# A change to a kernel

A Trainium2 kernel in raw Bass. Each change is traced through the code before it is run; then its result is given, and at the end why.

## The inputs

From the reference program:

~~~python
kernel_name = 'mk_adaln_attn_ffn_d1_seqx_r4_5e171e'
~~~

The reference program's inputs, by name, type and shape:

~~~text
x: float32 [64, 64, 512]
itok_B_1_198: int32 [64]
itok_Bx257_0_4111: int32 [64, 257]
itok_B_37_3939: int32 [64]
L0_cond_weights: float32 [200, 64, 64]
L0_attn_A_log: float32 [512, 16]
L0_attn_D: float32 [512]
L0_attn_x_proj_w: float32 [160, 512]
L0_attn_dt_proj_w: float32 [512, 128]
L0_attn_dt_proj_b: float32 [512]
L0_cond2_Wq: float32 [512, 512]
L0_cond2_Wk: float32 [256, 512]
L0_cond2_Wv: float32 [256, 512]
L0_cond2_Wo: float32 [512, 512]
L0_cond2_q_norm_scale: float32 [64]
L0_cond2_k_norm_scale: float32 [64]
L0_cond2_k_blocks: float32 [4112, 4, 16, 64]
L0_cond2_v_blocks: float32 [4112, 4, 16, 64]
L0_ffn_w_r: float32 [512]
L0_ffn_b_r: float32 []
L0_ffn_w1: float32 [512, 2048]
L0_ffn_b1: float32 [2048]
L0_ffn_w2: float32 [2048, 512]
L0_ffn_b2: float32 [512]
~~~

## The kernel

This version passes the check below. Parts that the changes do not touch are left out, as marked.

~~~python
from contextlib import ExitStack
import numpy as np
import concourse.bass as bass
from concourse import mybir
F32 = mybir.dt.float32
I32 = mybir.dt.int32
ALU = mybir.AluOpType
ACT = mybir.ActivationFunctionType
AX = mybir.AxisListType
P = 128
B, T, D = 64, 64, 512
NTOK = B * T
NCH = D // P
NST = 16
TILE = 512
NT = NTOK // TILE
BT = TILE // T
GRP = 128
NG = NTOK // GRP
H, G, HD = 8, 4, 64
HALF = HD // 2
BLOCK, WINDOW, NBLK = 16, 256, 257
NROW = B // 4 * NBLK * BLOCK
QW = H * HD + H
KV = 2 * G * HD
SCALE = 256.0 ** -0.5
EPS = 1e-6
NBUF = 8
NCONST = 11
NSLOT = 21
SC = 7
KC = SC * BLOCK
NKC = NSLOT // SC
NKEY = NSLOT * BLOCK
NKV = 8
NWS = 6
NWC = NWS // 2
SEL = T // 2
DF = 4 * D
NF = DF // P
NEG = -1.0e30
FAR = 1.0e6
MAGIC = 12582912.0
TWO_PI = (6.28125, 1.9340515136718750e-03, 1.2556659146e-06)
def wait(eng, sem, value, mark=None):
# ... lines 46 to 48 left out
    if mark and not isinstance(value, int):
# ... lines 50 to 56 stand in the diff
        def sem(name):
            return ctx.enter_context(nc.semaphore(name))
        psum = ctx.enter_context(nc.psum_tensor("scan_psum", [P, 8, 512], F32))
# ... lines 60 to 62 left out
        ident = sb("ident", [P, P])
# ... lines 64 to 70 left out
        bc = [sb(f"bc{i}", [P, 4, 2, TILE]) for i in range(2)]
        u = [sb(f"u{i}", [P, NCH, TILE]) for i in range(2)]
        delta = [sb(f"delta{i}", [P, NCH, TILE]) for i in range(2)]
        du = [sb(f"du{c}", [P, TILE]) for c in range(NCH)]
# ... lines 75 to 84 stand in the diff
        drg = sb("drg", [P, GRP])
# ... lines 86 to 103 left out
        len_i = sb("len_i", [P, NG], I32)
# ... lines 105 to 107 left out
        inv = sb("inv", [P, HALF])
        w_idx = sb("w_idx", [P, NG], I32)
        w_now = [sb(f"w_now{i}", [P, 1], I32) for i in range(2)]
# ... lines 111 to 116 stand in the diff
        rope_ok, zero_ok, zpair_ok = sem("rope_ok"), sem("zero_ok"), sem("zpair_ok")
# ... lines 118 to 131 left out
        dve_z, dve_dl, dve_ks, dve_kt = sem("dve_z"), sem("dve_dl"), sem("dve_ks"), sem("dve_kt")
# ... lines 133 to 138 stand in the diff
                s = 4 * t + q if isinstance(t, int) else None
# ... lines 140 to 164 left out
        def _(sp):
# ... lines 166 to 173 left out
            for dst, src in ((w_x, A["w_x"]), (w_dt, A["w_dt"]), (dt_bias, A["dt_bias"]), (a_log, A["a_log"]),
                             (skip_d, A["skip_d"]), (ident, A["ident"])):
                sp.dma_start(dst[:], src).then_inc(s_const, 16)
            sp.dma_start(inv[:], A["inv_freq"].partition_broadcast(P)).then_inc(s_const, 16)
            for h in range(2):
                rows = slice(64 * h, 64 * h + 64)
# ... lines 180 to 185 stand in the diff
                        wait(sp, st_bc[i], 16 * (t + 1), sp_mark)
                wait(sp, pool_hc, 16 * (4 * t + q - 1), sp_mark)
                sp.dma_start(bc[q % 2][:].rearrange("p a b c -> p (a b) c"),
# ... lines 189 to 193 left out
            def store_x1(t, c):
                wait(sp, act_y, 4 * t + c + 1, sp_mark)
                sp.dma_start(S["x1"][c][:, bass.ds(t * TILE, TILE)], x1[c][:]).then_inc(st_x1[c], 16)
            def quarter(t, h, q, parts):
                s = 4 * t + q
# ... lines 199 to 204 stand in the diff
                    load_xt(t + 1, 1)
# ... lines 206 to 220 left out
                if isinstance(t, int) and t == -1 and q == 0:
                    sp.dma_start(w_qkv[:], A["w_qkv"]).then_inc(s_qkvw, 16)
                if parts.fourth:
                    wait(sp, pool_k, 5 * (g_kv(t, q) + 1), sp_mark)
                    sp.dma_start(S["kv_new"][bass.ds(g_kv(t, q) * GRP, GRP), :], kvg[(q + 1) % 2][:]
                                 ).then_inc(st_kv[(q + 1) % 2], 16)
# ... lines 227 to 232 stand in the diff
            sp.wait_ge(rope_ok, 1)
            sp.dma_start(S["cos"], cos[:]).then_inc(st_rope, 16)
            sp.dma_start(S["sin"], sin[:]).then_inc(st_rope, 16)
# ... lines 236 to 242 left out
        def _(pool):
# ... lines 244 to 250 left out
            def keys(g, p):
# ... lines 252 to 256 left out
                for i in range(2):
                    pool.tensor_tensor(k_rot[:, :, HALF * i:HALF * i + HALF],
                                       k_n[:, :, HALF * (1 - i):HALF * (1 - i) + HALF],
                                       k_sin[:, HALF * i:HALF * i + HALF].unsqueeze(1)
                                       .to_broadcast([P, G, HALF]), ALU.mult).then_inc(pool_k, 1)
# ... lines 262 to 264 left out
                pool.tensor_tensor(kvg[p][:, 0:G * HD].rearrange("p (g d) -> p g d", g=G), k_par[:], k_rot[:],
# ... lines 266 to 271 stand in the diff
                        if n == 0:
# ... lines 273 to 279 stand in the diff
                    if n == 10 and parts.fourth:
                        keys(s - 5, (q + 1) % 2)
            for i in range(2):
# ... lines 283 to 288 stand in the diff
        @block.scalar
        def _(act):
            def quarter(t, h, q, parts):
# ... lines 292 to 347 left out
                def take_q():
# ... lines 349 to 352 left out
                    for j in range(H):
                        nc.scalar.activation(sq_junk[:, G + j, :], qk[1][:, HD * j:HD * j + HD], ACT.Square,
                                             accum_out=n_ss[:, G + j:G + j + 1]).then_inc(act_qs, 1)
                if parts.scan and q == 0:
                    act.wait_ge(dve_dl, 4 * (t + 1))
                for n in range(16):
                    if parts.scan:
# ... lines 360 to 366 stand in the diff
# ... lines 367 to 386 left out
                if isinstance(t, int) and t == -1:
# ... lines 388 to 390 left out
                    if q == 1:
                        act.wait_ge(c_sin, 1)
                        nc.scalar.activation(sin[:], rem, ACT.Sin).then_inc(c_a, 1)
# ... lines 394 to 400 stand in the diff
        def _(dve):
            done = [0]
            def link(ins):
                done[0] += 1
                ins.then_inc(c_dve, 1)
                dve.wait_ge(c_dve, done[0])
            dve.wait_ge(s_cond, 16 * 3)
# ... lines 408 to 415 stand in the diff
                    link(nc.vector.tensor_copy(pos_f[:], len_i[:]))
                    link(nc.vector.tensor_scalar(pos_f[:], pos_f[:], part[:, 0:1], None, ALU.add))
                    link(nc.vector.tensor_tensor(ang.rearrange("p (g f) -> p g f", f=HALF),
                                                 pos_f[:].unsqueeze(2).to_broadcast([P, NG, HALF]),
                                                 inv[:].unsqueeze(1).to_broadcast([P, NG, HALF]), ALU.mult))
                quart, shift = ((0.0, 0.0), (0.25, float(np.float32(np.pi / 2))))[which]
                link(nc.vector.tensor_scalar(turns, ang, float(1 / (2 * np.pi)), quart, ALU.mult, ALU.add))
                link(nc.vector.tensor_scalar(turns, turns, MAGIC, None, ALU.add))
                link(nc.vector.tensor_scalar(turns, turns, MAGIC, None, ALU.subtract))
                if which:
                    dve.wait_ge(c_a, 1)
                link(nc.vector.scalar_tensor_tensor(rem, turns, -TWO_PI[0], ang, ALU.mult, ALU.add))
                link(nc.vector.scalar_tensor_tensor(rem, turns, -TWO_PI[1], rem, ALU.mult, ALU.add))
                link(nc.vector.scalar_tensor_tensor(rem, turns, -TWO_PI[2], rem, ALU.mult, ALU.add))
                link(nc.vector.tensor_scalar(rem, rem, shift, 3.1415925, ALU.add, ALU.min))
                nc.vector.tensor_scalar(rem, rem, -3.1415925, None, ALU.max).then_inc(c_sin, 1)
# ... lines 432 to 439 left out
            def quarter(t, h, q, parts):
# ... lines 441 to 499 left out
                for n in range(16):
# ... lines 501 to 513 left out
                    if parts.scan:
# ... lines 515 to 517 left out
# ... lines 518 to 534 stand in the diff
                    g, p = s + 5, (q + 1) % 2
                    pe.wait_ge(ld_xp[p], 16 * (half(t, q + 5) + 1))
# ... lines 537 to 573 left out
                for n in range(16):
# ... lines 575 to 583 left out
                    if parts.scan:
                        c, e = n // 4, 16 * s + n
                        if q == 0 and n % 4 == 0:
                            wait(pe, act_y, 4 * (t - 1) + c + 1)
                            pe.wait_ge(dve_res, 4 * t + c + 1)
# ... lines 589 to 598 stand in the diff
        def sem(name):
            return ctx.enter_context(nc.semaphore(name))
        psum = ctx.enter_context(nc.psum_tensor("attn_psum", [P, 8, 512], F32))
        k_bank = [psum[:, i, 0:NKEY] for i in range(2)]
        q_bank = psum[:, 0, :]
# ... lines 604 to 607 left out
        ident = sb("ident2", [P, P])
        ones = sb("ones", [P, P])
        w_o = sb("w_o", [P, 4, D])
        w_r = sb("w_r", [P, D])
        b_r = sb("b_r", [P, 1])
        q_scale = sb("q_scale", [P, 2, HD])
        one_qs = sb("one_qs", [P, 2, HD])
        cos = sb("cos2", [P, NG * HALF])
        sin = sb("sin2", [P, NG * HALF])
        dist = sb("dist", [P, NKEY])
# ... lines 618 to 658 stand in the diff
# ... lines 659 to 682 left out
# ... lines 683 to 691 stand in the diff
# ... lines 692 to 700 left out
# ... lines 701 to 707 stand in the diff
                last = NG - 1
                self.own = m is None or m <= last
# ... lines 710 to 721 left out
        def unit(u):
# ... lines 723 to 752 stand in the diff
# ... lines 753 to 758 left out
            def store(m, i, h):
                wait(sp, act_xs, 2 * (m + 1), sp_mark)
                sp.dma_start(S["keep"][bass.ds(2 * i + h, 1)].rearrange("o s t -> (o s) t"),
                             keep_t[h][64 * h:64 * h + 64, :]).then_inc(st_keep[h], 16)
# ... lines 763 to 777 stand in the diff
                                 ).then_inc(now_ok, 1)
                pool.tensor_copy(new_now[s][:], idx_new[:, :, bass.ds(b, 1)].rearrange("p c o -> p (c o)")
                                 ).then_inc(now_ok, 1)
                wait(pool, now_ok, 2 * (b + 1), pool_mark)
# ... lines 782 to 804 left out
        def _(act):
# ... lines 806 to 845 left out
            def pair(m, i, j, r, parts):
                h = j % 2
                for k in range(8):
# ... lines 849 to 859 left out
                    if parts.own:
# ... lines 861 to 874 stand in the diff
# ... lines 875 to 878 left out
# ... lines 879 to 946 stand in the diff
                    v.tensor_tensor(out[:].rearrange("p (a f) -> p a f", a=2),
                                    table_[:, bass.ds(m * HALF, HALF)].unsqueeze(1).to_broadcast([P, 2, HALF]),
                                    one_qs[:, j, :].rearrange("p (a f) -> p a f", a=2), ALU.mult).then_inc(dve_qt, 1)
# ... lines 950 to 1008 left out
            def pair(m, i, j, r, parts):
                h = j % 2
                for k in range(8):
# ... lines 1012 to 1015 left out
                    if k < 7 and parts.own:
# ... lines 1017 to 1023 stand in the diff
# ... lines 1024 to 1028 left out
                        if k == 3:
# ... lines 1030 to 1036 stand in the diff
            straight_queries(0)
# ... lines 1038 to 1043 left out
            pairs(dve, pair)
# ... lines 1045 to 1066 stand in the diff
                qv = q_rot[:].rearrange("p h d -> p (h d)")
                for c in range(4):
                    mm = nc.tensor.transpose(q_bank[:, P * c:P * c + P], qv[:, P * c:P * c + P], ident[:])
                mm.then_inc(pe_q, 1)
# ... lines 1071 to 1109 left out
            def project(m, h, part):
                if part == 0:
                    pe.wait_ge(act_o, m + 1)
                    wait(pe, act_xs, 2 * m)
                for c in (2 * part, 2 * part + 1):
                    mm = nc.tensor.matmul(a_bank, o_t[h][:, c, :], w_o[:, c, :], start=(c == 0), stop=(c == 3))
                if part:
                    mm.then_inc(pe_a, 1)
            def router_row(m):
                pe.wait_ge(act_a, m + 1)
                pe.wait_ge(dve_diag, m + 1)
                nc.tensor.matmul(a_bank[:, 0:P], ones[:], r_diag[:], start=True, stop=True).then_inc(pe_row, 1)
# ... lines 1122 to 1128 left out
            def pair(m, i, j, r, parts):
                h = j % 2
                i1, j1 = (i, j + 1) if j < 3 else (i + 1, 0)
                for k in range(8):
# ... lines 1133 to 1145 left out
                    if k > 0 and parts.own:
# ... lines 1147 to 1172 stand in the diff
        def sb(name, shape, dt=F32):
            return ctx.enter_context(nc.sbuf_tensor(name, shape, dt))
        def sem(name):
            return ctx.enter_context(nc.semaphore(name))
        psum = ctx.enter_context(nc.psum_tensor("ffn_psum", [P, 8, 512], F32))
# ... lines 1178 to 1185 stand in the diff
        hid = sb("ffn_hid", [P, NF, TILE])
        y_sb = [sb(f"y_sb{i}", [P, D]) for i in range(2)]
# ... lines 1188 to 1195 stand in the diff
        pe_h, pe_y, pe_s = sem("pe_h"), sem("pe2_y"), sem("pe_s")
        act_h, dve_y, dve_r, sp_mark = sem("act_h"), sem("dve_y"), sem("dve_r"), sem("sp_mark3")
# ... lines 1198 to 1208 stand in the diff
                             ).then_inc(ld_keep[p], 16)
# ... lines 1210 to 1229 left out
            for j in range(2):
# ... lines 1231 to 1237 stand in the diff
                    act.wait_ge(pe_h, k + 1)
# ... lines 1239 to 1243 left out
            with act.Fori(1, NS) as s:
# ... lines 1245 to 1251 stand in the diff
                wait(dve, pe_s, 2 * (n - 1))
                nc.vector.tensor_tensor(y_sb[p][:], y_bank[p], b2[:], ALU.add).then_inc(dve_y, 1)
                for j in range(2):
# ... lines 1255 to 1257 left out
                    nc.vector.tensor_tensor(res[j][:].rearrange("p c t -> p (c t)"), s_bank[j],
                                            x1[j][:].rearrange("p c t -> p (c t)"), ALU.add).then_inc(dve_r, 1)
            for tt in range(NTT):
                tile(0, tt)
            with dve.Fori(1, NS) as s:
                for tt in range(NTT):
# ... lines 1264 to 1270 stand in the diff
                    k = NF * s + f
                    wait(pe, act_h, k - 1)
                    for c in range(NCH):
# ... lines 1274 to 1280 stand in the diff
                        wait(pe, dve_y, n - 1)
                        for f in range(NF):
                            if tt == 0:
                                pe.wait_ge(act_h, NF * s + f + 1)
# ... lines 1285 to 1302 left out
def program(nc, A, out):
    S = {}
    S["x1"] = nc.dram_tensor("x1_scratch", [NCH, P, NTOK], F32).ap()
    S["x1p"] = S["x1"].rearrange("c p t -> p c t")
    S["bc"] = nc.dram_tensor("bc_scratch", [2 * NST, NTOK], F32).ap()
    S["q"] = nc.dram_tensor("q_scratch", [NTOK, QW], F32).ap()
    S["kv_new"] = nc.dram_tensor("kv_scratch", [NTOK, KV], F32).ap()
    S["cos"] = nc.dram_tensor("cos_scratch", [P, NG * HALF], F32).ap()
    S["sin"] = nc.dram_tensor("sin_scratch", [P, NG * HALF], F32).ap()
    S["win"] = nc.dram_tensor("win_scratch", [NSLOT, B], F32).ap()
    S["wid"] = nc.dram_tensor("wid_scratch", [NWC, P], F32).ap()
# ... lines 1314 to 1322 stand in the diff
    x = inp["x"]
    a["x_pairs"] = f(x.reshape(NG, P, D))
# ... lines 1325 to 1359 left out
    half, seq = p // T, p % T
# ... lines 1361 to 1372 left out
    at = np.arange(2 * SEL)
# ... lines 1374 to 1387 left out
~~~

## The check

Each version is built for the chip and then run in the instruction-level simulator with its race detector on. The run must end, and the outputs must be finite and agree with the reference within bounds. A version can fail by a data race, a semaphore race, a deadlock, NaN or inf, wrong values, a read of memory that it has not written, or a refusal by the build. The simulator fills memory that was never written with NaN and refuses most reads of bytes that still belong to an earlier tile. The race detector takes semaphore waits and drains, with what follows from them, as order. Queue order serves between TensorE's matmuls and transposes, except in the row-tile case below; on another engine it does not order a compute instruction's write after an earlier compute instruction's read, whatever the distance. It also counts as data races, when nothing orders them, two engines on one PSUM bank and 32-partition quadrant, reads included; two matmuls from different row tiles of one tiling mode into one bank and quadrant; and two Pool instructions in which different Q7 cores both read or both write the same 16 partitions, the cores being counted from each operand's start partition. A wait on an engine's compute instruction covers its earlier compute instructions. Most reads of SBUF or PSUM bytes last written under another tensor's name are refused, padding included.

## Change 1, to the kernel above

~~~diff
--- before.py
+++ after.py
@@ -50,7 +50,7 @@
         eng.sem_inc(mark, 1)
 def half(t, k):
     return 2 * t + k // 2
-def scan_block(nc, A, S):
+def scan_block(nc, A, S, W):
     with ExitStack() as ctx:
         def sb(name, shape, dt=F32):
             return ctx.enter_context(nc.sbuf_tensor(name, shape, dt))
@@ -75,10 +75,10 @@
         xt_in = [sb(f"xt_in{i}", [P, TILE]) for i in range(2)]
         resid = [sb(f"resid{i}", [P, TILE]) for i in range(2)]
         x1 = [sb(f"x1_{c}", [P, TILE]) for c in range(NCH)]
-        decay = [sb(f"decay{i}", [P, TILE]) for i in range(NBUF)]
+        decay = sb("decay", [P, NBUF, TILE])
         dbu = sb("dbu", [P, 4, TILE])
         hid = sb("hid", [P, NBUF, TILE])
-        hc = [sb(f"hc{i}", [P, TILE]) for i in range(NBUF)]
+        hc = sb("hc", [P, NBUF, TILE])
         x_pair = [sb(f"x_pair{i}", [P, D]) for i in range(2)]
         w_rows = [sb(f"w_rows{i}", [P, HD]) for i in range(2)]
         w_pair = [sb(f"w_pair{i}", [P, 2 * HD]) for i in range(2)]
@@ -111,6 +111,40 @@
         ang, turns, rem = (hid[:, 2 * i:2 * i + 2, :].rearrange("p a b -> p (a b)") for i in range(3))
         cos = sb("cos", [P, NG * HALF])
         sin = sb("sin", [P, NG * HALF])
+        def lay(buf, at, *shape):
+            n = int(np.prod(shape))
+            view = buf[:, at:at + n]
+            if len(shape) == 3:
+                view = view.rearrange("p (a b c) -> p a b c", b=shape[1], c=shape[2])
+            elif len(shape) == 2:
+                view = view.rearrange("p (a b) -> p a b", b=shape[1])
+            return view
+        flat = [decay[:].rearrange("p a b -> p (a b)"), bc[1][:].rearrange("p a b c -> p (a b c)"),
+                hc[:].rearrange("p a b -> p (a b)")]
+        nw = NWC * P
+        placed = lay(flat[0], 0, NWC, SC, KC)
+        all_blk = lay(flat[0], NWC * SC * KC, NSLOT * B)
+        later = lay(flat[1], 0, NWC, nw)
+        beats = lay(flat[1], NWC * nw, NWC, nw)
+        all_wid = lay(flat[1], 2 * NWC * nw, nw)
+        ids, table, junk = (lay(flat[1], (2 * NWC + 1) * nw + i * NBLK, NBLK) for i in range(3))
+        match = lay(flat[2], 0, NWC, NSLOT * B)
+        table_i = sb("table_i", [P, NBLK], I32)
+        lens_i = sb("lens_i", [P, 1 + B], I32)
+        sh_i = sb("sh_i", [P, 1 + B], I32)
+        small = [t[:] for t in x1]
+        lens_f, q_blk, rest, first = (lay(small[0], i * (1 + B), 1 + B) for i in range(4))
+        slots, win = (lay(small[0], 4 * (1 + B) + i * NSLOT, NSLOT) for i in range(2))
+        w_slots, w_slot0, wid = (lay(small[0], 4 * (1 + B) + 2 * NSLOT + i * NWC, NWC) for i in range(3))
+        tau0, tau, cover, alive, token = (lay(small[1], i * NWC * BLOCK, NWC, BLOCK) for i in range(5))
+        off_in, tok0 = (lay(small[1], 5 * NWC * BLOCK + i, 1) for i in range(2))
+        win_t = lay(small[2], 0, B)[0:NSLOT]
+        wid_t = lay(small[2], B, P)[0:NWC]
+        row_blk = lay(small[2], B + P, NKC, B)[0:KC]
+        far = lay(small[3], 0, NKC * B)[0:KC]
+        mask_at, idx_old, idx_new = W["mask_at"], W["idx_old"], W["idx_new"]
+        s_idx, c_idx, c_pe, filled = sem("s_idx"), sem("c_idx"), sem("c_pe"), sem("filled")
+        st_blk, ld_blk, idx_ok = sem("st_blk"), sem("ld_blk"), sem("idx_ok")
         s_cond, s_const, s_qkvw = sem("s_cond"), sem("s_const"), sem("s_qkvw")
         c_a, c_neg, c_dve, c_sin = sem("c_a"), sem("c_neg"), sem("c_dve"), sem("c_sin")
         widx_ok, wnow_ok, wpair_ok = sem("widx_ok"), sem("wnow_ok"), sem("wpair_ok")
@@ -133,6 +167,11 @@
         dve_ms, act_rs, act_qs, dve_qr = sem("dve_ms"), sem("act_rs"), sem("act_qs"), sem("dve_qr")
         pool_hc, pool_k = sem("pool_hc"), sem("pool_k")
         sp_mark, pool_mark = sem("sp_mark"), sem("pool_mark")
+        C_MASK = 12
+        C_IDS = C_MASK + 2 + NSLOT + NWC
+        C_TURNED = C_IDS + 4 + 2
+        C_BEATS = C_TURNED + 2 * NWC
+        C_PLACED = C_BEATS + 1 + SC
         block = ctx.enter_context(nc.Block())
         class Parts:
             def __init__(self, t, q):
@@ -180,6 +219,25 @@
                 sp.dma_start(len_i[rows, :], A["lens_pair"][h].partition_broadcast(64)).then_inc(s_const, 16)
             for i in range(2):
                 sp.dma_start(k_scale[:, i, :], A["k_scale2"][i].partition_broadcast(P)).then_inc(s_const, 16)
+            for dst, src in ((ids, A["ids"]), (w_slot0, A["w_slot0"]), (tau0, A["tau0"]),
+                             (tok0, A["tok0"]), (off_in, A["off_in"]), (later, A["later"])):
+                sp.dma_start(dst, src).then_inc(s_idx, 16)
+            for h in range(2):
+                rows = slice(64 * h, 64 * h + 64)
+                sp.dma_start(table_i[rows, :], A["table"]).then_inc(s_idx, 16)
+                sp.dma_start(lens_i[rows, 0:1], A["lens"]).then_inc(s_idx, 16)
+            sp.dma_start(lens_i[:, 1:1 + B], A["lens_row"].partition_broadcast(P)).then_inc(s_idx, 16)
+            def spread_ids():
+                sp.wait_ge(c_idx, C_TURNED)
+                sp.dma_start(S["win"], win_t).then_inc(st_blk, 16)
+                sp.dma_start(S["wid"], wid_t).then_inc(st_blk, 16)
+                sp.wait_ge(st_blk, 32)
+                by_slot = S["win"].rearrange("(c j) b -> j c b", j=SC)
+                for j in range(SC):
+                    sp.dma_start(row_blk[BLOCK * j:BLOCK * j + BLOCK, :, :], by_slot[j].partition_broadcast(BLOCK)
+                                 ).then_inc(ld_blk, 16)
+                sp.dma_start(all_blk, S["win"].rearrange("s b -> (s b)").partition_broadcast(P)).then_inc(ld_blk, 16)
+                sp.dma_start(all_wid, S["wid"].rearrange("s b -> (s b)").partition_broadcast(P)).then_inc(ld_blk, 16)
             def load_bc(t, q):
                 if q == 0:
                     for i in range(4):
@@ -199,6 +257,8 @@
                 if parts.gather:
                     load_x(s + 6, q % 2)
                 if parts.next_scan:
+                    if isinstance(t, int) and t == 0 and q == 0:
+                        sp.wait_ge(idx_ok, 2)
                     load_bc(t if q < 3 else t + 1, (q + 1) % 4)
                 if q == 3 and parts.next_scan:
                     load_xt(t + 1, 0)
@@ -227,6 +287,8 @@
                 if q == 3 and parts.scan:
                     for c in range(3):
                         store_x1(t, c)
+                if isinstance(t, int) and t == -2:
+                    spread_ids()
             def g_kv(t, q):
                 return 4 * t + q - 5
             quarters(sp, quarter)
@@ -266,6 +328,8 @@
                                    ALU.add).then_inc(pool_k, 1)
             def quarter(t, h, q, parts):
                 s = 4 * t + q
+                if isinstance(t, int) and s == 0:
+                    pool.wait_ge(idx_ok, 2)
                 for n in range(16):
                     if parts.scan:
                         i, e = n % 4, 16 * s + n
@@ -273,7 +337,7 @@
                             pool.wait_ge(ld_bc[q % 2], 16 * (half(t, q) + 1))
                         wait(pool, pe_hc, e + 1 - NBUF)
                         pool.wait_ge(dve_h, e + 1)
-                        pool.tensor_tensor(hc[n % NBUF][:], hid[:, n % NBUF, :], bc[q % 2][:, i, 1, :],
+                        pool.tensor_tensor(hc[:, n % NBUF, :], hid[:, n % NBUF, :], bc[q % 2][:, i, 1, :],
                                            ALU.mult).then_inc(pool_hc, 1)
                     if n == 3 and parts.gather:
                         weights(s + 6, q % 2)
@@ -283,6 +347,7 @@
                 pool.memset(w_pair[i][:], 0.0).then_inc(zpair_ok, 1)
             pool.wait_ge(widx_ok, 1)
             weights(0, 0)
+            pool.memset(placed, 0.0).then_inc(filled, 1)
             quarters(pool, quarter)
             for i in range(2):
                 pool.wait_ge(ld_w[i], 16 * NG // 2)
@@ -360,7 +425,7 @@
                         c, i, e = n // 4, n % 4, 16 * s + n
                         wait(act, dve_h, e + 1 - NBUF)
                         nc.scalar.activation(
-                            decay[n % NBUF].rearrange("p (b t) -> p b t", t=T)[:, :, 1:T],
+                            decay[:, n % NBUF, :].rearrange("p (b t) -> p b t", t=T)[:, :, 1:T],
                             delta[h][:, c, :].rearrange("p (b t) -> p b t", t=T)[:, :, 1:T],
                             ACT.Exp, scale=neg_a[:, NST * c + 4 * q + i:NST * c + 4 * q + i + 1]).then_inc(act_exp, 1)
                     if n == 0 and parts.first:
@@ -394,7 +459,8 @@
                     if q == 2:
                         act.wait_ge(c_sin, 2)
                         nc.scalar.activation(cos[:], rem, ACT.Sin).then_inc(c_a, 1)
-                        act.wait_ge(zero_ok, NBUF + 1)
+                    if q == 3:
+                        act.wait_ge(zero_ok, 2)
             act.wait_ge(zpair_ok, 2)
             quarters(act, quarter)
         @block.vector
@@ -408,8 +474,69 @@
             link(nc.vector.tensor_copy(cond_f[:], cond_i[:]))
             link(nc.vector.tensor_scalar(cond_f[:], cond_f[:], 64.0, part[:, 0:1], ALU.mult, ALU.add))
             nc.vector.tensor_copy(w_idx[:], cond_f[:]).then_inc(widx_ok, 1)
-            for i in range(NBUF):
-                nc.vector.memset(decay[i].rearrange("p (b t) -> p b t", t=T)[:, :, 0:1], 0.0).then_inc(zero_ok, 1)
+            v = nc.vector
+            count = [0]
+            def mark(ins):
+                count[0] += 1
+                ins.then_inc(c_idx, 1)
+            def chained(ins):
+                mark(ins)
+                dve.wait_ge(c_idx, count[0])
+            dve.wait_ge(s_idx, 16 * 11)
+            mark(v.tensor_copy(table, table_i[:]))
+            mark(v.tensor_copy(lens_f, lens_i[:]))
+            chained(v.tensor_scalar(sh_i[:], lens_i[:], 4, None, ALU.arith_shift_right))
+            chained(v.tensor_copy(q_blk, sh_i[:]))
+            chained(v.scalar_tensor_tensor(rest, q_blk, -float(BLOCK), lens_f, ALU.mult, ALU.add))
+            chained(v.tensor_scalar(first, lens_f, -float(WINDOW - 1), 0.0, ALU.add, ALU.max))
+            chained(v.tensor_copy(sh_i[:], first))
+            chained(v.tensor_scalar(sh_i[:], sh_i[:], 4, None, ALU.arith_shift_right))
+            chained(v.tensor_copy(first, sh_i[:]))
+            chained(v.tensor_scalar(first, first, float(NBLK - NSLOT), None, ALU.min))
+            chained(v.scalar_tensor_tensor(mask_at[:], first, float(BLOCK), lens_f, ALU.mult, ALU.subtract))
+            chained(v.tensor_scalar(mask_at[:], mask_at[:], WINDOW / 2 - 0.5, None, ALU.add))
+            assert count[0] == C_MASK
+            mark(v.tensor_scalar(slots, ids[:, 0:NSLOT], first[:, 0:1], None, ALU.add))
+            chained(v.tensor_scalar(w_slots, w_slot0, q_blk[:, 0:1], None, ALU.add))
+            for n in range(NSLOT + NWC):
+                at, to = (slots[:, n:n + 1], win[:, n:n + 1]) if n < NSLOT else \
+                    (w_slots[:, n - NSLOT:n - NSLOT + 1], wid[:, n - NSLOT:n - NSLOT + 1])
+                chained(v.scalar_tensor_tensor(junk, ids, at, table, ALU.is_equal, ALU.mult, accum_out=to))
+            assert count[0] == C_IDS
+            def turned_ids():
+                chained(v.tensor_scalar(tau, tau0, rest[:, 0:1], None, ALU.subtract))
+                chained(v.tensor_scalar(cover, tau, 0.0, None, ALU.is_ge))
+                chained(v.scalar_tensor_tensor(cover.rearrange("p c o -> p (c o)"), tau.rearrange("p c o -> p (c o)"),
+                                            float(T), cover.rearrange("p c o -> p (c o)"), ALU.is_lt, ALU.mult))
+                chained(v.tensor_scalar(token, tau, tok0[:, 0:1], None, ALU.add))
+                dve.wait_ge(c_pe, 1)
+                mark(v.tensor_copy(win_t, y[0][0:NSLOT, 0:B]))
+                mark(v.tensor_copy(wid_t, y[0][0:NWC, P:2 * P]))
+                assert count[0] == C_TURNED
+            def compare_ids():
+                dve.wait_ge(ld_blk, 16 * 9)
+                for c in range(NWC):
+                    mark(v.scalar_tensor_tensor(beats[:, c, :], all_wid, wid[:, c:c + 1], later[:, c, :],
+                                                ALU.is_equal, ALU.mult))
+                    mark(v.tensor_scalar(match[:, c, :], all_blk, wid[:, c:c + 1], None, ALU.is_equal))
+                assert count[0] == C_BEATS
+                v.tensor_scalar(idx_old[:], row_blk, float(BLOCK), off_in[0:KC, 0:1], ALU.mult, ALU.add
+                                ).then_inc(idx_ok, 1)
+            def place_tokens():
+                dve.wait_ge(c_pe, 2)
+                chained(v.scalar_tensor_tensor(alive.rearrange("p c o -> p (c o)"), y[0][:, 0:NWC * BLOCK], 0.5,
+                                            cover.rearrange("p c o -> p (c o)"), ALU.is_lt, ALU.mult))
+                dve.wait_ge(filled, 2)
+                for j in range(SC):
+                    mark(v.tensor_tensor(placed[:, :, j, BLOCK * j:BLOCK * j + BLOCK], alive, token, ALU.mult))
+                assert count[0] == C_PLACED
+            def last_writers():
+                dve.wait_ge(c_pe, 3)
+                winner = y[1][0:KC, 0:NKC * B]
+                chained(v.tensor_scalar(far, winner, 0.5, FAR, ALU.is_lt, ALU.mult))
+                v.scalar_tensor_tensor(idx_new[:].rearrange("p c b -> p (c b)"), winner, -1.0, far, ALU.add, ALU.add
+                                       ).then_inc(idx_ok, 1)
+                v.memset(decay[:].rearrange("p i (b t) -> p (i b) t", t=T)[:, :, 0:1], 0.0).then_inc(zero_ok, 1)
             dve.wait_ge(s_const, 16 * NCONST)
             def tables(which):
                 if which == 0:
@@ -518,17 +645,43 @@
                         dve.wait_ge(act_exp, e + 1)
                         dve.wait_ge(dve_dbu, e + 1)
                         wait(dve, pool_hc, e + 1 - NBUF)
-                        nc.vector.tensor_tensor_scan(hid[:, n % NBUF, :], decay[n % NBUF][:], dbu[:, n % 4, :], 0.0,
+                        nc.vector.tensor_tensor_scan(hid[:, n % NBUF, :], decay[:, n % NBUF, :], dbu[:, n % 4, :], 0.0,
                                                      ALU.mult, ALU.add).then_inc(dve_h, 1)
+                if isinstance(t, int) and t == -2:
+                    turned_ids()
                 if isinstance(t, int) and t == -1:
-                    if q < 2:
-                        tables(q)
+                    if q == 0:
+                        tables(0)
+                        compare_ids()
+                    if q == 1:
+                        tables(1)
+                        place_tokens()
                     if q == 2:
                         scales()
+                        last_writers()
             quarters(dve, quarter)
         @block.tensor
         def _(pe):
             pe.wait_ge(s_const, 16 * NCONST)
+            def turn_ids():
+                pe.wait_ge(c_idx, C_IDS)
+                nc.tensor.matmul(y[0][0:NSLOT, 0:B], win[0:B, :], ident[0:B, 0:B], start=True, stop=True)
+                nc.tensor.matmul(y[0][0:NWC, P:2 * P], wid, ident[:], start=True, stop=True).then_inc(c_pe, 1)
+            def count_later():
+                pe.wait_ge(c_idx, C_BEATS)
+                for c in range(NWC):
+                    for c2 in range(NWC):
+                        mm = nc.tensor.matmul(y[0][:, BLOCK * c:BLOCK * c + BLOCK], beats[:, c2, P * c:P * c + P],
+                                              cover[:, c2, :], start=(c2 == 0), stop=(c2 == NWC - 1))
+                mm.then_inc(c_pe, 1)
+            def take_last():
+                pe.wait_ge(c_idx, C_PLACED)
+                for n in range(SC * NWC):
+                    j, c = n // NWC, n % NWC
+                    mm = nc.tensor.matmul(y[1][0:KC, 0:NKC * B], placed[:, c, j, :],
+                                          match[:, c, :].rearrange("p (c j b) -> p j c b", c=NKC, j=SC)[:, j, :, :],
+                                          start=(n == 0), stop=(n == SC * NWC - 1))
+                mm.then_inc(c_pe, 1)
             def quarter(t, h, q, parts):
                 s = 4 * t + q
                 def project_u():
@@ -589,10 +742,17 @@
                             nc.tensor.matmul(y[c], ident[:], resid[c % 2][:], start=True, stop=False
                                              ).then_inc(pe_res, 1)
                         pe.wait_ge(pool_hc, e + 1)
-                        nc.tensor.matmul(y[c], ident[:], hc[n % NBUF][:], start=False,
+                        nc.tensor.matmul(y[c], ident[:], hc[:, n % NBUF, :], start=False,
                                          stop=(q == 3 and n % 4 == 3)).then_inc(pe_hc, 1)
+                if isinstance(t, int) and t < 0:
+                    if t == -2:
+                        turn_ids()
+                    if t == -1 and q == 1:
+                        count_later()
+                    if t == -1 and q == 2:
+                        take_last()
             quarters(pe, quarter)
-def attention_block(nc, A, S):
+def attention_block(nc, A, S, W):
     with ExitStack() as ctx:
         def sb(name, shape, dt=F32):
             return ctx.enter_context(nc.sbuf_tensor(name, shape, dt))
@@ -618,41 +778,7 @@
         own = sb("own", [P, P])
         before = sb("before", [P, P])
         slot_no = sb("slot_no", [P, SEL * 2])
-        ids = sb("ids", [P, NBLK])
-        table_i = sb("table_i", [P, NBLK], I32)
-        table = sb("table", [P, NBLK])
-        len_i = sb("len2_i", [P, 1 + B], I32)
-        len_f = sb("len_f", [P, 1 + B])
-        sh_i = sb("sh_i", [P, 1 + B], I32)
-        q_blk = sb("q_blk", [P, 1 + B])
-        rest = sb("rest", [P, 1 + B])
-        first = sb("first", [P, 1 + B])
-        mask_at = sb("mask_at", [P, 1 + B])
-        slots = sb("slots", [P, NSLOT])
-        w_slots = sb("w_slots", [P, NWC])
-        w_slot0 = sb("w_slot0", [P, NWC])
-        junk = sb("junk", [P, NBLK])
-        win = sb("win", [P, NSLOT])
-        wid = sb("wid", [P, NWC])
-        win_t = sb("win_t", [NSLOT, B])
-        wid_t = sb("wid_t", [NWC, P])
-        row_blk = sb("row_blk", [KC, NKC, B])
-        all_blk = sb("all_blk", [P, NSLOT * B])
-        all_wid = sb("all_wid", [P, NWC * P])
-        later = sb("later", [P, NWC, NWC * P])
-        beats = sb("beats", [P, NWC, NWC * P])
-        off_in = sb("off_in", [P, 1])
-        tau0 = sb("tau0", [P, NWC, BLOCK])
-        tau = sb("tau", [P, NWC, BLOCK])
-        cover = sb("cover", [P, NWC, BLOCK])
-        alive = sb("alive", [P, NWC, BLOCK])
-        tok0 = sb("tok0", [P, 1])
-        token = sb("token", [P, NWC, BLOCK])
-        placed = sb("placed", [P, NWC, SC, KC])
-        match = sb("match", [P, NWC, NSLOT * B])
-        far = sb("far", [KC, NKC * B])
-        idx_old = sb("idx_old", [KC, NKC, B], I32)
-        idx_new = sb("idx_new", [KC, NKC, B], I32)
+        mask_at, idx_old, idx_new = W["mask_at"], W["idx_old"], W["idx_new"]
         old_now = [sb(f"old_now{i}", [KC, NKC], I32) for i in range(NKV)]
         new_now = [sb(f"new_now{i}", [KC, NKC], I32) for i in range(NKV)]
         kv = [sb(f"kv{i}", [KC, NKC, KV]) for i in range(NKV)]
@@ -683,9 +809,8 @@
         keep_t = [sb(f"keep_t{i}", [P, P]) for i in range(2)]
         xs = [sb(f"xs{i}", [P, NCH, 2 * SEL]) for i in range(2)]
         s_c = sem("a_const")
-        c_dve, c_pe = sem("c2_dve"), sem("c2_pe")
-        st_blk, ld_blk = sem("st_blk"), sem("ld_blk")
-        idx_ok, now_ok, pool_mark = sem("idx_ok"), sem("now_ok"), sem("pool_mark2")
+        s_w = sem("s_w_ffn")
+        scale_ok, now_ok, pool_mark = sem("scale_ok"), sem("now_ok"), sem("pool_mark2")
         sp_mark, dve_mark = sem("sp_mark2"), sem("dve_mark2")
         filled = sem("filled")
         ld_old = [sem(f"ld_old{i}") for i in range(NKV)]
@@ -701,7 +826,7 @@
         dve_qc, dve_qt, dve_q, dve_mask = sem("dve_qc"), sem("dve_qt"), sem("dve_q"), sem("dve_mask")
         dve_sm, dve_nt, dve_sh, dve_p = sem("dve_sm"), sem("dve_nt"), sem("dve_sh"), sem("dve_p")
         dve_rc, dve_diag, dve_keep = sem("dve_rc"), sem("dve_diag"), sem("dve_keep")
-        NC = 23
+        NC = 12
         block = ctx.enter_context(nc.Block())
         class Parts:
             def __init__(self, m):
@@ -723,30 +848,13 @@
             return u // 4, u // 2 % 2, u % 2
         @block.sync
         def _(sp):
-            for dst, src in ((ident, A["ident"]), (ids, A["ids"]), (w_slot0, A["w_slot0"]), (tau0, A["tau0"]),
-                             (tok0, A["tok0"]), (off_in, A["off_in"]), (later, A["later"]), (dist, A["dist"]),
-                             (own, A["own"]), (before, A["before"]), (slot_no, A["slot_no"]), (w_o, A["w_o"]),
-                             (cos, S["cos"]), (sin, S["sin"])):
+            for dst, src in ((ident, A["ident"]), (dist, A["dist"]), (own, A["own"]), (before, A["before"]),
+                             (slot_no, A["slot_no"]), (cos, S["cos"]), (sin, S["sin"]), (w_o, A["w_o"])):
                 sp.dma_start(dst[:], src).then_inc(s_c, 16)
-            for half in range(2):
-                rows = slice(64 * half, 64 * half + 64)
-                sp.dma_start(table_i[rows, :], A["table"]).then_inc(s_c, 16)
-                sp.dma_start(len_i[rows, 0:1], A["lens"]).then_inc(s_c, 16)
-            sp.dma_start(len_i[:, 1:1 + B], A["lens_row"].partition_broadcast(P)).then_inc(s_c, 16)
             sp.dma_start(w_r[:], A["w_r"].partition_broadcast(P)).then_inc(s_c, 16)
             sp.dma_start(b_r[:], A["b_r"].partition_broadcast(P)).then_inc(s_c, 16)
             for s in range(2):
                 sp.dma_start(q_scale[:, s, :], A["q_scale2"][s].partition_broadcast(P)).then_inc(s_c, 16)
-            sp.wait_ge(c_dve, C_TURNED)
-            sp.dma_start(S["win"], win_t[:]).then_inc(st_blk, 16)
-            sp.dma_start(S["wid"], wid_t[:]).then_inc(st_blk, 16)
-            sp.wait_ge(st_blk, 32)
-            by_slot = S["win"].rearrange("(c j) b -> j c b", j=SC)
-            for j in range(SC):
-                sp.dma_start(row_blk[BLOCK * j:BLOCK * j + BLOCK, :, :], by_slot[j].partition_broadcast(BLOCK)
-                             ).then_inc(ld_blk, 16)
-            sp.dma_start(all_blk[:], S["win"].rearrange("s b -> (s b)").partition_broadcast(P)).then_inc(ld_blk, 16)
-            sp.dma_start(all_wid[:], S["wid"].rearrange("s b -> (s b)").partition_broadcast(P)).then_inc(ld_blk, 16)
             def load_q(m, h):
                 wait(sp, dve_q, 3 * (m - 2) + 1, sp_mark)
                 sp.dma_start(q_in[h][:], S["q"][bass.ds(m * GRP, GRP), :]).then_inc(ld_q[h], 16)
@@ -763,15 +871,16 @@
                 sp.dma_start(S["xsp"][:, :, bass.ds(m * 2 * SEL, 2 * SEL)], xs[h][:]).then_inc(st_xs[h], 16)
             load_q(0, 0)
             load_q(1, 1)
+            sp.dma_start(W["w1"][:], A["w1"]).then_inc(s_w, 16)
+            sp.dma_start(W["w2"][:], A["w2"]).then_inc(s_w, 16)
             pairs(sp, pair)
+            sp.wait_ge(s_w, 32)
             for h in range(2):
                 sp.wait_ge(st_keep[h], 16 * NG // 2)
                 sp.wait_ge(st_xs[h], 16 * NG // 2)
         @block.gpsimd
         def _(pool):
-            nc.gpsimd.memset(placed[:], 0.0).then_inc(filled, 1)
             nc.gpsimd.memset(ones[:], 1.0).then_inc(filled, 1)
-            pool.wait_ge(idx_ok, 2)
             def gather_old(b, s):
                 wait(pool, pe_pv, 4 * (b + 1 - NKV), pool_mark)
                 pool.tensor_copy(old_now[s][:], idx_old[:, :, bass.ds(b, 1)].rearrange("p c o -> p (c o)")
@@ -861,14 +970,13 @@
                         take_p(m, k)
                     if k == 0 and parts.prev:
                         take_o(m - 1, 1 - h)
-                    if k == 2 and parts.prev2:
+                    if k == 3 and parts.prev2:
                         take_rows(m - 2, r - 1, h)
                     if k == 6 and parts.prev:
                         take_a(m - 1, 1 - h)
                     if k in (3, 6) and parts.nxt:
                         distance(m + 1, k // 6)
             act.wait_ge(s_c, 16 * NC)
-            act.wait_ge(c_dve, C_MASK)
             distance(0, 0)
             distance(0, 1)
             take_k(0, 0)
@@ -879,68 +987,13 @@
             pairs(act, pair)
         @block.vector
         def _(dve):
-            done = [0]
-            def mark(ins):
-                done[0] += 1
-                ins.then_inc(c_dve, 1)
-                return ins
-            def link(ins):
-                mark(ins)
-                dve.wait_ge(c_dve, done[0])
             dve.wait_ge(s_c, 16 * NC)
             v = nc.vector
-            mark(v.tensor_scalar(one_qs[:, 0, :], q_scale[:, 0, :], 1.0, None, ALU.add))
-            mark(v.tensor_scalar(one_qs[:, 1, 0:HALF], q_scale[:, 1, 0:HALF], -1.0, -1.0, ALU.mult, ALU.add))
-            mark(v.tensor_scalar(one_qs[:, 1, HALF:HD], q_scale[:, 1, HALF:HD], 1.0, None, ALU.add))
-            mark(v.tensor_copy(table[:], table_i[:]))
-            mark(v.tensor_copy(len_f[:], len_i[:]))
-            link(v.tensor_scalar(sh_i[:], len_i[:], 4, None, ALU.arith_shift_right))
-            link(v.tensor_copy(q_blk[:], sh_i[:]))
-            link(v.scalar_tensor_tensor(rest[:], q_blk[:], -float(BLOCK), len_f[:], ALU.mult, ALU.add))
-            link(v.tensor_scalar(first[:], len_f[:], -float(WINDOW - 1), 0.0, ALU.add, ALU.max))
-            link(v.tensor_copy(sh_i[:], first[:]))
-            link(v.tensor_scalar(sh_i[:], sh_i[:], 4, None, ALU.arith_shift_right))
-            link(v.tensor_copy(first[:], sh_i[:]))
-            link(v.tensor_scalar(first[:], first[:], float(NBLK - NSLOT), None, ALU.min))
-            link(v.scalar_tensor_tensor(mask_at[:], first[:], float(BLOCK), len_f[:], ALU.mult, ALU.subtract))
-            link(v.tensor_scalar(mask_at[:], mask_at[:], WINDOW / 2 - 0.5, None, ALU.add))
-            assert done[0] == C_MASK
-            mark(v.tensor_scalar(slots[:], ids[:, 0:NSLOT], first[:, 0:1], None, ALU.add))
-            link(v.tensor_scalar(w_slots[:], w_slot0[:], q_blk[:, 0:1], None, ALU.add))
-            for n in range(NSLOT + NWC):
-                at, to = (slots[:, n:n + 1], win[:, n:n + 1]) if n < NSLOT else \
-                    (w_slots[:, n - NSLOT:n - NSLOT + 1], wid[:, n - NSLOT:n - NSLOT + 1])
-                link(v.scalar_tensor_tensor(junk[:], ids[:], at, table[:], ALU.is_equal, ALU.mult, accum_out=to))
-            assert done[0] == C_IDS
-            link(v.tensor_scalar(tau[:], tau0[:], rest[:, 0:1], None, ALU.subtract))
-            link(v.tensor_scalar(cover[:], tau[:], 0.0, None, ALU.is_ge))
-            link(v.scalar_tensor_tensor(cover[:].rearrange("p c o -> p (c o)"), tau[:].rearrange("p c o -> p (c o)"),
-                                        float(T), cover[:].rearrange("p c o -> p (c o)"), ALU.is_lt, ALU.mult))
-            link(v.tensor_scalar(token[:], tau[:], tok0[:, 0:1], None, ALU.add))
-            dve.wait_ge(c_pe, 1)
-            mark(v.tensor_copy(win_t[:], q_bank[0:NSLOT, 0:B]))
-            mark(v.tensor_copy(wid_t[:], q_bank[0:NWC, P:2 * P]))
-            assert done[0] == C_TURNED
-            dve.wait_ge(ld_blk, 16 * 9)
-            for c in range(NWC):
-                mark(v.scalar_tensor_tensor(beats[:, c, :], all_wid[:], wid[:, c:c + 1], later[:, c, :],
-                                            ALU.is_equal, ALU.mult))
-                mark(v.tensor_scalar(match[:, c, :], all_blk[:], wid[:, c:c + 1], None, ALU.is_equal))
-            assert done[0] == C_BEATS
-            v.tensor_scalar(idx_old[:], row_blk[:], float(BLOCK), off_in[0:KC, 0:1], ALU.mult, ALU.add
-                            ).then_inc(idx_ok, 1)
-            dve.wait_ge(c_pe, 2)
-            link(v.scalar_tensor_tensor(alive[:].rearrange("p c o -> p (c o)"), q_bank[:, 0:NWC * BLOCK], 0.5,
-                                        cover[:].rearrange("p c o -> p (c o)"), ALU.is_lt, ALU.mult))
-            dve.wait_ge(filled, 2)
-            for j in range(SC):
-                mark(v.tensor_tensor(placed[:, :, j, BLOCK * j:BLOCK * j + BLOCK], alive[:], token[:], ALU.mult))
-            assert done[0] == C_PLACED
-            dve.wait_ge(c_pe, 3)
-            winner = k_bank[0][0:KC, 0:NKC * B]
-            link(v.tensor_scalar(far[:], winner, 0.5, FAR, ALU.is_lt, ALU.mult))
-            v.scalar_tensor_tensor(idx_new[:].rearrange("p c b -> p (c b)"), winner, -1.0, far[:], ALU.add, ALU.add
-                                   ).then_inc(idx_ok, 1)
+            v.tensor_scalar(one_qs[:, 0, :], q_scale[:, 0, :], 1.0, None, ALU.add).then_inc(scale_ok, 1)
+            v.tensor_scalar(one_qs[:, 1, 0:HALF], q_scale[:, 1, 0:HALF], -1.0, -1.0, ALU.mult, ALU.add
+                            ).then_inc(scale_ok, 1)
+            v.tensor_scalar(one_qs[:, 1, HALF:HD], q_scale[:, 1, HALF:HD], 1.0, None, ALU.add).then_inc(scale_ok, 1)
+            dve.wait_ge(scale_ok, 3)
             def scale_queries(m, i, h):
                 wait(dve, dve_q, 3 * m)
                 for out, table_, j in ((q_cos, cos, 0), (q_sin, sin, 1)):
@@ -1017,7 +1070,7 @@
                         norms(m, k + 1)
                     if k == 7 and parts.nxt:
                         norms(m + 1, 0)
-                    if k == 0 and parts.prev2:
+                    if k == 1 and parts.prev2:
                         router_keep(m - 2, h)
                     if parts.nxt:
                         if k == 0:
@@ -1030,7 +1083,7 @@
                             add_queries(m + 1)
                         if k in (4, 7):
                             masks(m + 1, k // 7)
-                    if k == 6 and parts.prev:
+                    if k == 7 and parts.prev:
                         router_score(m - 1, 1 - h)
             scale_queries(0, 0, 0)
             cross_queries(0)
@@ -1045,22 +1098,6 @@
         @block.tensor
         def _(pe):
             pe.wait_ge(s_c, 16 * NC)
-            pe.wait_ge(c_dve, C_IDS)
-            nc.tensor.matmul(q_bank[0:NSLOT, 0:B], win[0:B, :], ident[0:B, 0:B], start=True, stop=True)
-            nc.tensor.matmul(q_bank[0:NWC, P:2 * P], wid[:], ident[:], start=True, stop=True).then_inc(c_pe, 1)
-            pe.wait_ge(c_dve, C_BEATS)
-            for c in range(NWC):
-                for c2 in range(NWC):
-                    mm = nc.tensor.matmul(q_bank[:, BLOCK * c:BLOCK * c + BLOCK], beats[:, c2, P * c:P * c + P],
-                                          cover[:, c2, :], start=(c2 == 0), stop=(c2 == NWC - 1))
-            mm.then_inc(c_pe, 1)
-            pe.wait_ge(c_dve, C_PLACED)
-            for n in range(SC * NWC):
-                j, c = n // NWC, n % NWC
-                mm = nc.tensor.matmul(k_bank[0][0:KC, 0:NKC * B], placed[:, c, j, :],
-                                      match[:, c, :].rearrange("p (c j b) -> p j c b", c=NKC, j=SC)[:, j, :, :],
-                                      start=(n == 0), stop=(n == SC * NWC - 1))
-            mm.then_inc(c_pe, 1)
             def turn_q(m, h):
                 pe.wait_ge(dve_q, 3 * (m + 1))
                 wait(pe, act_kt, 2 * (2 * m + 1))
@@ -1147,26 +1184,20 @@
                         values(m, j, k - 1)
                     if k == 0 and parts.prev:
                         values(m - 1, (j - 1) % 4, 7)
-                    if k in (3, 5) and parts.prev:
-                        project(m - 1, 1 - h, k // 5)
-                    if k == 7 and parts.prev:
-                        router_row(m - 1)
-                    if k == 1 and parts.prev2:
+                    if k in (4, 5) and parts.prev:
+                        project(m - 1, 1 - h, k - 4)
+                    if k == 0 and parts.prev2:
+                        router_row(m - 2)
+                    if k == 2 and parts.prev2:
                         router_take(m - 2, h)
-            pe.wait_ge(filled, 2)
-            pe.wait_ge(idx_ok, 2)
+            pe.wait_ge(filled, 1)
             turn_k(0, 0, 0, 0)
             turn_q(0, 0)
             turn_k(0, 0, 0, 1)
             scores(0, 0, 0)
             scores(0, 0, 1)
             pairs(pe, pair)
-C_MASK = 15
-C_IDS = C_MASK + 2 + NSLOT + NWC
-C_TURNED = C_IDS + 4 + 2
-C_BEATS = C_TURNED + 2 * NWC
-C_PLACED = C_BEATS + 1 + SC
-def ffn_block(nc, A, S, out):
+def ffn_block(nc, A, S, W, out):
     NS = NG * 2 * SEL // TILE
     NTT = TILE // P
     with ExitStack() as ctx:
@@ -1178,8 +1209,7 @@
         h_bank = [psum[:, i, :] for i in range(3)]
         y_bank = [psum[:, 3 + i, :] for i in range(2)]
         s_bank = [psum[:, 5 + i, :] for i in range(3)]
-        w1 = sb("w1", [P, NCH, DF])
-        w2 = sb("w2", [P, NF, D])
+        w1, w2 = W["w1"], W["w2"]
         b1 = sb("b1", [P, NF])
         b2 = sb("b2", [P, D])
         xs = sb("xs_in", [P, NCH, TILE])
@@ -1188,8 +1218,7 @@
         keep_t = [sb(f"keep_in{i}", [P, P]) for i in range(2)]
         x1 = [sb(f"x1_in{i}", [P, NCH, P]) for i in range(2)]
         res = [sb(f"res{i}", [P, NCH, P]) for i in range(2)]
-        s_w = [sem(f"s_w{i}") for i in range(3)]
-        ld_xs = sem("ld_xs")
+        ld_b1, ld_b2, ld_xs = sem("ld_b1"), sem("ld_b2"), sem("ld_xs")
         ld_keep = [sem(f"ld_keep{i}") for i in range(2)]
         ld_x1 = [sem(f"ld2_x1{i}") for i in range(2)]
         st_res = [sem(f"st_res{i}") for i in range(2)]
@@ -1198,11 +1227,9 @@
         block = ctx.enter_context(nc.Block())
         @block.sync
         def _(sp):
-            sp.dma_start(w1[:], A["w1"]).then_inc(s_w[0], 16)
-            sp.dma_start(b1[:], A["b1"]).then_inc(s_w[0], 16)
             sp.dma_start(xs[:], S["xsp"][:, :, 0:TILE]).then_inc(ld_xs, 16)
-            sp.dma_start(w2[:], A["w2"]).then_inc(s_w[1], 16)
-            sp.dma_start(b2[:], A["b2"].partition_broadcast(P)).then_inc(s_w[1], 16)
+            sp.dma_start(b1[:], A["b1"]).then_inc(ld_b1, 16)
+            sp.dma_start(b2[:], A["b2"].partition_broadcast(P)).then_inc(ld_b2, 16)
             def loads(n, p):
                 wait(sp, pe_s, 2 * (n - 1), sp_mark)
                 sp.dma_start(keep_t[p][:], S["keep"][bass.ds(2 * n, 2)].rearrange("j s t -> (j s) t")
@@ -1231,7 +1258,7 @@
                 sp.wait_ge(st_res[j], 16 * NG // 2)
         @block.scalar
         def _(act):
-            act.wait_ge(s_w[0], 32)
+            act.wait_ge(ld_b1, 16)
             def tile(s):
                 for f in range(NF):
                     k = NF * s + f
@@ -1245,7 +1272,7 @@
                 tile(s)
         @block.vector
         def _(dve):
-            dve.wait_ge(s_w[1], 32)
+            dve.wait_ge(ld_b2, 16)
             def tile(s, tt):
                 n, p = NTT * s + tt, tt % 2
                 dve.wait_ge(pe_y, n + 1)
@@ -1264,7 +1291,6 @@
                     tile(s, tt)
         @block.tensor
         def _(pe):
-            pe.wait_ge(s_w[0], 32)
             def tile(s):
                 pe.wait_ge(ld_xs, 16 * (s + 1))
                 for f in range(NF):
@@ -1274,7 +1300,6 @@
                         mm = nc.tensor.matmul(h_bank[f % 2], w1[:, c, P * f:P * f + P], xs[:, c, :],
                                               start=(c == 0), stop=(c == NCH - 1))
                     mm.then_inc(pe_h, 1)
-                pe.wait_ge(s_w[1], 32)
                 for tt in range(NTT + 1):
                     if tt < NTT:
                         n, p = NTT * s + tt, tt % 2
@@ -1314,9 +1339,15 @@
     S["keep"] = nc.dram_tensor("keep_scratch", [NG, 2 * SEL, P], F32).ap()
     S["xs"] = nc.dram_tensor("xs_scratch", [NCH, P, NG * 2 * SEL], F32).ap()
     S["xsp"] = S["xs"].rearrange("c p t -> p c t")
-    scan_block(nc, A, S)
-    attention_block(nc, A, S)
-    ffn_block(nc, A, S, out)
+    with ExitStack() as ctx:
+        W = {"mask_at": ctx.enter_context(nc.sbuf_tensor("mask_at", [P, 1 + B], F32)),
+             "idx_old": ctx.enter_context(nc.sbuf_tensor("idx_old", [KC, NKC, B], I32)),
+             "idx_new": ctx.enter_context(nc.sbuf_tensor("idx_new", [KC, NKC, B], I32))}
+        scan_block(nc, A, S, W)
+        W["w1"] = ctx.enter_context(nc.sbuf_tensor("w1", [P, NCH, DF], F32))
+        W["w2"] = ctx.enter_context(nc.sbuf_tensor("w2", [P, NF, D], F32))
+        attention_block(nc, A, S, W)
+        ffn_block(nc, A, S, W, out)
 def layouts(inp):
     f = np.ascontiguousarray
     a = {}
~~~

### Trace

1. The diff, hunk by hunk.
   - Signatures: `scan_block` and `attention_block` take `W`. `ffn_block` takes it too.
   - `decay` and `hc` become single tensors `[P, 8, 512]`.
   - New `lay` views lie over `decay`, `bc[1]`, `hc` and `x1`. New semaphores are `s_idx, c_idx, c_pe, filled, st_blk, ld_blk, idx_ok`, and the `C_*` constants move in.
   - SP: 11 index loads on `s_idx`, `spread_ids` at t = -2, and a wait on `idx_ok` before the `load_bc` of t = 0, q = 0.
   - Pool: `idx_ok` wait at s = 0, `hc` indexing, and a memset of `placed` on `filled`.
   - ACT: `decay` indexing, and the `zero_ok` wait becomes 2 at q = 3.
   - DVE: index chain ahead of `s_const`, then `turned_ids`, `compare_ids`, `place_tokens`, `last_writers`.
   - PE: `turn_ids`, `count_later`, `take_last` on banks `y[0]` and `y[1]`.
   - Attention: index code and tensors removed, NC 23 to 12, FFN weights prefetched on `s_w`, router steps moved by k, `filled` wait 2 to 1.
   - FFN: weights from `W`, with `ld_b1` and `ld_b2`.
   - `program`: `W` tensors allocated outside the blocks.

2. Do the views fit? In `decay` (4096 floats), `placed` is 3·7·112 = 2352 and `all_blk` is 1344, ending at 3696. In `bc[1]` (4·2·512 = 4096), `later` and `beats` take 1152 each, `all_wid` 384 and the three 257-wide rows 771, ending at 3459. `match` is 3·1344 = 4032 of the 4096 in `hc`. In `x1`, the four rests end at 311, 242, 384 and 192 of 512. All fit, none overlaps a neighbour, and each is read under the name of the tensor that was written.

3. Counts on loads. `s_idx` gets 6 + 2·2 + 1 = 11 increments of 16, and `dve.wait_ge(s_idx, 16 * 11)` asks for that. `ld_blk` gets 7 + 2 = 9, and `16 * 9` is waited. `st_blk` gets 32. In attention, `s_c` gets 8 + 2 + 2 = 12, equal to `NC = 12`. These close.

4. Counts on `c_idx`. The first chain makes table, lens_f, sh_i, q_blk, rest, first, sh_i, sh_i, first, first, mask_at, mask_at: 12 = `C_MASK`. Then 2 + 21 + 3 gives 38, 4 + 2 gives 44, 6 gives 50, and 1 + 7 gives 58. The asserts hold if `turned_ids` runs once. `g, p = s + 5` has g = 0 at s = -5, which is t = -2, q = 3, the natural first quarter. The quarter driver is in left-out lines, but a t = -2 with one quarter agrees with that index.

5. Are the same-engine DVE steps ordered? `chained` waits for all the marks so far, for example `sh_i` waits for 3, which also covers `table` and `lens_f`. `win_t` is copied after `dve.wait_ge(c_pe, 1)`, and SP reads it after `C_TURNED`. `count_later` writes `y[0]` after `C_BEATS` = 50, above the 44 that covers the DVE reads of that bank. `alive` reads `y[0]` after `c_pe` 2. No two engines are in that bank at once, and the Trainium skill's bank-and-quadrant rule is met.

6. Does the handover across engines close without a cycle? PE at t = -2 waits for 38, made by DVE before its quarters. DVE at t = -2 waits for `c_pe` 1. SP then waits for 44 and spreads. DVE at (-1, 0) waits for `ld_blk` 144 and reaches 50. PE at (-1, 1) waits for 50 and gives `c_pe` 2. DVE at (-1, 1) runs `place_tokens`, waits for `c_pe` 2, and makes 51 with `alive`. Up to here each wait has its supplier earlier.

7. What comes next in `place_tokens`? The line is `dve.wait_ge(filled, 2)`. Who raises `filled`? In the scan block the semaphore is created by this change: `s_idx, c_idx, c_pe, filled = sem("s_idx"), sem("c_idx"), sem("c_pe"), sem("filled")`.
   - The only increment printed in that block is on Pool: `pool.memset(placed, 0.0).then_inc(filled, 1)`. It stands outside any loop, ahead of `quarters(pool, quarter)`, so the value becomes 1 and stays there.
   - In the version before, the 2 was made of two memsets, `placed` and `ones`. The second still exists as `nc.gpsimd.memset(ones[:], 1.0).then_inc(filled, 1)`, but in the attention block, on that block's own `filled = sem("filled")`. There `pe.wait_ge(filled, 2)` was lowered to 1; the DVE wait that moved was not.

8. Could an unseen line raise it? The left-out lines of the scan block are the same as before the change, when the printed scan code created no such semaphore. The attention block's memset also runs on Pool only after Pool has finished its scan quarters. Those contain `pool.wait_ge(idx_ok, 2)` at s = 0, whose second increment comes from `last_writers` on DVE, after the blocked wait. So no later code can release it.

9. What stops with it? DVE never reaches the seven `placed` writes, so `c_idx` stays at 51. PE in `take_last` waits for 58 for ever. ACT, if no wait stops it earlier, waits at (-1, 3) for `zero_ok` 2, whose memset is in `last_writers`. SP, if no wait stops it earlier, waits for `idx_ok` 2 at t = 0, q = 0. Every engine comes to rest, on every schedule, since the missing increment is a count and not a matter of timing.

10. The remaining places. `zero_ok` falls from 8 memsets plus one to one memset plus one, so 2 agrees with the former `NBUF + 1`. The memset of column 0 in `decay` follows `c_pe` 3, so it comes after the matmul reads of `placed`. In attention, `mask_at`, `idx_old` and `idx_new` are read under their own names. `w1` and `w2` are loaded in attention, and `sp.wait_ge(s_w, 32)` closes that block on SP. The attention space total grows by 64 KiB of weights less about 50 KiB of removed tensors; the total cannot be formed, as the other tensors are left out. The router's new k positions touch code that is left out and are not reached in any case.

11. Is there an earlier fault? The build-time asserts balance, the views are legal, and up to (-1, 1) no unordered pair is seen in the printed lines. A refusal for space in attention is possible but cannot be shown. The wait for 2 on a semaphore that gets 1 is certain. The forecast is a hang of the scan block in its prologue, at DVE's `filled` wait.

Verdict before the run: it deadlocks (chance of passing: 3 in 100).

### Result

The version deadlocked.

~~~text
DeadlockException: Deadlock detected!
simulate(): machine quiescent with 48 timeline(s) still parked — deadlock:
  core 0 I-117: parked on SemWait { wait: SyncWait { sync_type: semaphore, id: 149, ant_name: Some("act_dr"), wait_mode: sem_ge_imm, wait_value: Some(10), wait_reg: None }, receive_overhead_ns: 0 }
  core 0 I-3083: parked on SemWait { wait: SyncWait { sync_type: semaphore, id: 159, ant_name: Some("dve_z"), wait_mode: sem_ge_imm, wait_value: Some(4), wait_reg: None }, receive_overhead_ns: 4 }
  core 0 I-5640: parked on SemWait { wait: SyncWait { sync_type: semaphore, id: 103, ant_name: Some("filled"), wait_mode: sem_ge_imm, wait_value: Some(2), wait_reg: None }, receive_overhead_ns: 7 }
  core 0 I-945: parked on SemWait { wait: SyncWait { sync_type: semaphore, id: 106, ant_name: Some("idx_ok"), wait_mode: sem_ge_imm, wait_value: Some(2), wait_reg: None }, receive_overhead_ns: 8 }
[cut]
~~~

## Trying a fix

Step 7 found it. Timeline `I-5640`, parked on `filled` with `wait_value: Some(2)`, is DVE in `place_tokens`; Pool's memset of `placed` gives 1. `idx_ok` 2 waits on `last_writers` behind it. The wait must ask for 1, since the memset of `ones` stayed in attention.

~~~diff
--- before.py
+++ after.py
@@ -527,5 +527,5 @@
                 chained(v.scalar_tensor_tensor(alive.rearrange("p c o -> p (c o)"), y[0][:, 0:NWC * BLOCK], 0.5,
                                             cover.rearrange("p c o -> p (c o)"), ALU.is_lt, ALU.mult))
-                dve.wait_ge(filled, 2)
+                dve.wait_ge(filled, 1)
                 for j in range(SC):
                     mark(v.tensor_tensor(placed[:, :, j, BLOCK * j:BLOCK * j + BLOCK], alive, token, ALU.mult))
~~~

With 1, DVE still waits for the zero fill of `placed`, then brings `c_idx` to 58. PE gives `c_pe` 3, and `last_writers` raises `idx_ok` to 2 and makes its `zero_ok` increment. No new count or space arises. What remains is a second fault that the hang hid: the handover of the views at t = 0, or the shifted router steps in attention, both of which rest partly on left-out lines. The printed orders there agree. Chance of passing: 86 in 100.

The patched version passed the check.

The run confirms that the lowered wait is met and that the moved index code and router steps pass the check; the patched version was not run on a chip. It cures the fault: the wait now asks for exactly the zero fill of `placed`, so the seven writes stay ordered after it and nothing of the change is given up. The `filled` wait on PE in attention was already 1, and no other printed wait needs mending.

## Why change 1 failed

A wait for at least a count needs a threshold that can be reached by increments which are not themselves held behind that wait, and on `filled` in the scan block the most that they give is 1. The rule comes from the code's arithmetic; the Trainium skill's page on debugging hangs names unsatisfiable semaphore waits as a usual cause. Before the change the DVE wait and both Pool memsets were in the attention block, and the memsets stood ahead of its `pool.wait_ge(idx_ok, 2)`, which kept the 2 reachable. A chip would hang too; not run.

The trace in hindsight. The trace's forecast was right, and by the real cause: step 7 decided it. The recount agrees: 12, 38, 44, 50 and 58 on `c_idx`, 11 loads on `s_idx`, 9 on `ld_blk`, 12 on `s_c`, and views ending at 3696, 3459 and 4032.

Step 9's resting places for PE, ACT and SP assume that no left-out wait stops them earlier. The printed message shows neither the wait for 58 nor `zero_ok`, its one wait on `idx_ok` may be Pool's and not SP's, and it is cut, so those places are not confirmed. It does show timelines parked on `act_dr` for 10 and on `dve_z` for 4, waits that stand in left-out lines and that step 9 does not name. Step 10's "plus one" on `zero_ok` and step 4's single quarter at t = -2 also rest on left-out lines. The patched version settles the doubts over attention space and the moved router steps for this check. Its run named no second fault, so the second fault that the try calls remaining was only a doubt.

To carry over. When code that waits on a semaphore is moved into another block, recount which increments moved with it: a threshold summed over several producers must drop when one of them stays behind, unless another increment takes its place, and every wait on that semaphore needs the same recount.
